# A change to a kernel

A Trainium2 kernel in raw Bass. Each change is traced through the code before it is run; then its result is given, and at the end why.

## The inputs

From the reference program:

~~~python
kernel_name = 'mk_cond_seq_d2_seqx_r4_0ed798'
~~~

The reference program's inputs, by name, type and shape:

~~~text
x: float32 [8, 512, 256]
itok_B_0_15: int32 [8]
itok_B_34_63: int32 [8]
fside_Bx16xSxS_0: float32 [8, 16, 512, 512]
mask_Bx1xSxS_bk0: bool [8, 1, 512, 512]
L0_cond_down_W: float32 [64, 256]
L0_cond_down_b: float32 [64]
L0_cond_up_W: float32 [256, 64]
L0_cond_up_b: float32 [256]
L0_cond_expert_W: float32 [16, 64, 64]
L0_cond_expert_b: float32 [16, 64]
L0_cond_domain_emb: float32 [16, 64]
L0_cond_ln_gamma: float32 [256]
L0_cond_ln_beta: float32 [256]
L1_cond_W_ada: float32 [256, 512]
L1_cond_b_ada: float32 [512]
L1_cond_Wq: float32 [256, 256]
L1_cond_bq: float32 [256]
L1_cond_Wk: float32 [256, 256]
L1_cond_bk: float32 [256]
L1_cond_Wv: float32 [256, 256]
L1_cond_bv: float32 [256]
L1_cond_Wo: float32 [256, 256]
L1_cond_bo: float32 [256]
L1_cond_W1: float32 [256, 1024]
L1_cond_b1: float32 [1024]
L1_cond_W2: float32 [1024, 256]
L1_cond_b2: float32 [256]
L1_cond_g2: float32 [256]
L1_cond_beta2: float32 [256]
~~~

## The kernel

This version passes the check below. Parts that the changes do not touch are left out, as marked.

~~~python
from contextlib import ExitStack
import numpy as np
import concourse.bass as bass
from concourse import mybir
F32 = mybir.dt.float32
BF16 = mybir.dt.bfloat16
I32 = mybir.dt.int32
U8 = mybir.dt.uint8
ALU = mybir.AluOpType
ACT = mybir.ActivationFunctionType
P = 128
B, S, D = 8, 512, 256
H, HD = 16, 16
A, E = 64, 16
F = 1024
EPS = 1e-5
CH = 256
NCH = B * S // CH
CT = D // P
FT = F // P
GH = 4
# ... lines 22 to 24 left out
KT = S // P
LAG = 3
PARTS = dict(q=(0, 1, 2, 0, 1, 2, 0, 1), k=(1, 2, 0, 2, 0, 1, 0, 1))
NB = 8
XR = 4
# ... lines 30 to 49 left out
VEC = {"bq": 0, "bk": 2, "g2": 4, "beta2": 6, "b1": 8, "down_b": 16, "freq": 17}
# ... lines 51 to 60 left out
    at = MID
    if m == NCH - 2:
        at = dict(wo=(10.0, 10.3), x2=11.6, st2=12.3, mv2=13.3, copy=14.0, hn=16.0, ht=17.3)
    if m == NCH - 1:
        at = dict(wo=(9.6, 10.0), x2=10.3, st2=10.6, mv2=11.0, copy=11.3, hn=12.0, ht=12.3)
    return absolute(at, m + 1)
def ffn_at(f):
    at, i = dict(FFN, hT=FFN["hT"] - TI), f + 2
    if f == NCH - 3:
        at = dict(at, w1=(0.3, 1.0, 2.0, 3.0, 5.0, 5.3, 10.6, 11.0), tanh=(2.3, 4.3, 7.0, 12.3),
                  gate=(3.3, 5.3, 8.0, 13.3), w2=(5.6, 8.0, 12.0, 15.3, 16.0, 16.6, 17.0, 18.0), out=19.3, store=20.0)
    if f == NCH - 2:
        i = f + 1
        at = dict(hT=18.3, w1=(19.0, 20.0, 20.3, 21.0, 24.0, 24.6, 25.0, 26.0), tanh=(21.3, 22.3, 25.6, 27.3),
                  gate=(22.3, 23.3, 26.3, 28.0), w2=(26.6, 27.6, 28.6, 30.3, 42.3, 42.6, 43.0, 43.3), out=44.3,
                  store=45.0)
    if f == NCH - 1:
        i = f + 1
        at = dict(hT=13.0, w1=(14.0, 14.3, 14.6, 15.0, 15.3, 15.6, 16.0, 16.3), tanh=(14.6, 15.3, 16.0, 16.6),
                  gate=(15.0, 15.6, 16.3, 17.0), w2=(17.3, 17.6, 18.0, 18.3, 18.6, 19.0, 19.3, 19.6), half=18.6, out=20.0,
                  store_half=20.0, store=21.0)
# ... lines 82 to 85 left out
def wait(eng, sem, value):
    if value <= 0:
        return
    eng.wait_ge(sem, value)
# ... lines 90 to 106 left out
def build(nc, x, x_t, t_tok, e_tok, bias, mask, downT, upT, up_b, experts, gamma, beta,
          w_ada, b_ada, wq, wk, wv, bv, wo, bo, w1, w2, b2, vecs, ident_in, out):
    x_v = x.rearrange("(c j p) d -> c p j d", j=2, p=P)
    xt_v = x_t.rearrange("(k p) (b t) -> b p k t", p=P, t=S)
# ... lines 111 to 119 left out
    emb_d = dram("emb_rows", (B, 2 * D), F32)
    with ExitStack() as ctx:
# ... lines 122 to 127 left out
        ident = sb("ident", [P, P])
        down_w = sb("down_w", [P, CT, P])
        fold = sb("fold", [A + 1, B, D])
        wq_s = sb("wq_s", [P, CT, D])
        wk_s = sb("wk_s", [P, CT, D])
# ... lines 133 to 138 left out
        bo_r = sb("bo_r", [P, D])
        bv_r = sb("bv_r", [P, D])
        b2_r = sb("b2_r", [P, D])
        vec = sb("vec", [P, 18])
        nbq = sb("nbq", [P, 2])
# ... lines 144 to 149 left out
        v_all = [sb(f"v_all{b}", [P, KT, HD + 2 * HD * H]) for b in range(2)]
        pT = [sb(f"pT{g}", [P, GH, KT, CH]) for g in range(2)]
        mx = sb("mx", [P, TI])
        xin = sb("xin", [P, 2, D])
        xT = sb("xT", [P, CT, S])
        xT1 = [sb(f"xT1{n}", [P, CT, CH]) for n in range(2)]
        h2 = sb("h2", [A + 1, S])
        mod = sb("mod", [P, 2 * D])
        xm = sb("xm", [P, 2, D])
        xs = sb("xs", [P, XR, 2, D])
# ... lines 160 to 163 left out
        mv1 = [sb(f"mv1{n}", [P, 2, 2]) for n in range(2)]
        rs0 = [sb(f"rs0{n}", [P, 2]) for n in range(2)]
        rs1 = [sb(f"rs1{n}", [P, 2]) for n in range(2)]
# ... lines 167 to 179 left out
        outb = sb("outb", [P, 2 * D])
# ... lines 181 to 185 left out
        pt0 = pT[0][:, :, :, :].rearrange("p h k q -> p (h k q)")
        w_ada_s = pt0[:, 0:1024].rearrange("p (j n) -> p j n", j=2)
        ew_all = pt0[0:A, 1024:1024 + B * (A + 2)].rearrange("p (b o) -> p b o", b=B)
        ew_fin = pt0[0:A, 1600:1600 + B * A].rearrange("p (b o) -> p b o", b=B)
        ew_t = pt0[0:A + 1, 2144:2144 + B * (A + 1)].rearrange("p (b o) -> p b o", b=B)
        ada_r = pt0[:, 2688:3200]
# ... lines 192 to 203 stand in the diff
        la, lb, lc = ps("la"), ps("lb"), ps("lc")
        def norm_bank(a):
            return sc[0] if a == 1 else la
        def q_bank(c):
# ... lines 208 to 220 left out
        def picks(what, part):
            at = slice(P * (part % 2), P * (part % 2 + 1))
            if what == "k":
                tile = stk[:, 0, 12:16, at] if part < 2 else stk[:, 1, 12:16, 0:P]
            else:
                tile = stq[:, 12:16, at] if part < 2 else stk[:, 1, 12:16, P:2 * P]
            return tile.rearrange("p h (s d) -> p h s d", d=HD)
        def stack_bank(what, h):
# ... lines 229 to 236 stand in the diff
            banks = {NCH - 1: (lc, sc[0], sc[1], tp[0]), NCH - 2: (lc, lb, lc, lb), NCH - 3: (lc, lb, lc, lc)}
            return banks.get(f, (lc, lc, lc, lc))[p]
        def w2_rows(f, j):
            return pv[:, 0:D] if f == NCH - 1 and j == 1 else la[:, j * D:(j + 1) * D]
# ... lines 241 to 246 left out
        names = """
            vec_in down_in ada_in up_in norm_in k_w_in q_w_in v_w_in b2_in wo_in w1_in w2_in expert0_in experts_in
            idx_ready setup_act setup_chain eff0 eff emb_sum emb_ready emb_out turned0 turned spread0
            spread fold_sum folded scaled w1_parts p_w1_sums a_w1_scaled d_w1 mask_in mask_ready masked
            sc_ready smax probs pt_ready copied_v copied_a pv_done x_in x1_in xt_in p_down
# ... lines 252 to 258 stand in the diff
        stk_in = [sem(f"stk_in{g}") for g in range(NG)]
        k_out = [[sem(f"k_out{e}{m}") for m in range(2)] for e in range(2)]
        q0_out = sem("q0_out")
        block = ctx.enter_context(nc.Block())
        @block.sync
        def _(sp):
            def load(sem_name, pairs):
                for dst, src in pairs:
                    sp.dma_start(dst, src).then_inc(s[sem_name], 16)
            def load_bias(n):
                wait(sp, s["pt_ready"], 2 * (n - NB) + 2)
                i, hh = n // H, n % H
                sp.dma_start(bias_s[:, n % NB, :, :], bias_v[(i // 2) * H + head_of(hh), i % 2]
                             ).then_inc(bias_in[n % NB], 16)
# ... lines 273 to 288 left out
            def store_early_keys(c, m):
                if m == 0:
                    sp.wait_ge(s["half_lo"], c + 1)
# ... lines 292 to 296 left out
            def load_queries(i, g):
# ... lines 298 to 301 left out
                for row, parts, _ in RUNS:
                    n = parts * HD
                    sp.dma_start(stq[row:row + n, GH * g:GH * g + GH, :],
                                 q_rows[i, g % 2, 0:n, GH * (g // 2):GH * (g // 2) + GH, :]).then_inc(stq_in[g], 16)
            def load_half_keys(b, g, e):
                wait(sp, s["sc_ready"], TI * (2 * b - 1) + TG * (g + 1))
                sp.wait_ge(k_out[e][g % 2], 32 * (b + 1))
                for row, parts, k0 in RUNS:
                    n = parts * HD
                    sp.dma_start(stk[row:row + n, e, GH * g:GH * g + GH, :],
                                 k_rows[2 * b + e, g % 2, k0 * HD:k0 * HD + n, GH * (g // 2):GH * (g // 2) + GH, :]
                                 ).then_inc(stk_in[g], 16)
            def load_keys(b, g):
# ... lines 315 to 328 stand in the diff
                sp.dma_start(mod[:, :], emb_d[b:b + 1].to_broadcast([P, 2 * D])).then_inc(s["mod_in"], 16)
            def load_expert(b, done):
                e = sp.value_load(idx_i[0:1, b:b + 1], min_val=0, max_val=E - 1)
                load(done, [(ew_all[:, b, :], experts[bass.ds(e, 1)].rearrange("e a o -> (e a) o"))])
            load("vec_in", [(e_i[:, :], e_tok.to_broadcast([P, B])), (t_i[:, :], t_tok.to_broadcast([P, B])),
                            (vec[:, :], vecs), (ident[:, :], ident_in)])
            load("down_in", [(down_w[:, :, 0:A], downT.rearrange("(c p) a -> p c a", p=P))])
            load_xt(0)
# ... lines 337 to 359 stand in the diff
            sp.dma_start(q_d[0, 0].rearrange("n p t -> p n t"), qb[:, :, 0:CH]).then_inc(q0_out, 16)
            load_mod(1)
            store_early_keys(0, 1)
# ... lines 363 to 375 left out
            def body(i, attn, prev, nxt, pre, qv, down):
                a, c = i + 2, i + 1
                AT = SP_AT
                def steps(t, at):
# ... lines 380 to 406 left out
                    for f in range(max(0, i - 2), min(i, NCH)):
                        when = ffn_at(f)
                        if f == NCH - 1 and at in (when["store_half"], when["store"]):
                            j = 0 if at == when["store_half"] else 1
                            if j == 0:
                                sp.wait_ge(s["d_out_half"], 1)
                            else:
                                sp.wait_ge(s["d_out"], f + 1)
                            sp.dma_start(out_v[f][:, j, :], outb[:, j * D:(j + 1) * D]
                                         ).then_inc(s["out_half_out"] if j == 0 else s["out_out"], 16)
                        elif at == when["store"]:
                            sp.wait_ge(s["d_out"], f + 1)
                            sp.dma_start(out_v[f], outb[:, :].rearrange("p (j n) -> p j n", j=2)
                                         ).then_inc(s["out_out"], 16)
# ... lines 421 to 423 left out
            sp.wait_ge(s["out_half_out"], 16)
            sp.wait_ge(s["out_out"], 16 * NCH)
        @block.gpsimd
        def _(pool):
            count = [0]
            def link(ins):
                count[0] += 1
                ins.then_inc(s["pool_chain"], 1)
# ... lines 432 to 456 stand in the diff
                pool.wait_ge(s["mask_ready"], i + 1)
                tile = bias_s[:, n % NB, :, :]
                pool.tensor_tensor(tile, mask_f[:, :, :], tile, ALU.subtract).then_inc(s["masked"], 1)
            def convert_mask(i):
                pool.wait_ge(s["mask_in"], 16 * (i + 1))
                wait(pool, s["masked"], H * i)
# ... lines 463 to 468 left out
            def inverse0(a):
                pool.wait_ge(s["d_mv0"], a + 1)
                wait(pool, s["d_mv1"], a - 1)
                rsqrt(mv0[a % 2][:, :, 1], rs0[a % 2][:, :]).then_inc(s["g_rs0"], 1)
            def inverse1(a):
                pool.wait_ge(s["d_mv1"], a + 1)
                wait(pool, s["d_xm"], a - 1)
                rsqrt(mv1[a % 2][:, :, 1], rs1[a % 2][:, :]).then_inc(s["g_rs1"], 1)
# ... lines 477 to 511 stand in the diff
                AT = POOL_AT
                for hh in range(H + 1):
                    if pre and hh == AT["rs0"]:
# ... lines 515 to 521 left out
                    if i > 0 and hh == (9 if i == NCH - 1 else AT["rs2"]):
# ... lines 523 to 527 left out
                        rows = x2s[m % 2][:, :].rearrange("p (j n) -> p j n", j=2)
# ... lines 529 to 534 left out
        def _(pe):
            def transposes(dst, src, done):
                for ct in range(CT):
                    for j in range(2):
                        last = pe.transpose(dst[:, ct * CH + j * P:ct * CH + (j + 1) * P],
                                            src[:, j, ct * P:(ct + 1) * P], ident[:, :])
                last.then_inc(s[done], 1)
            def adapter_down(b, ct):
# ... lines 543 to 549 stand in the diff
                pe.wait_ge(s["a_gelu"], a // 2 + 1)
# ... lines 551 to 558 stand in the diff
            def project(bank, w, c, mt):
                for ct in range(CT):
                    last = pe.matmul(bank[:, mt * CH:(mt + 1) * CH], w[:, ct, mt * P:(mt + 1) * P],
                                     xT1[c % 2][:, ct, :], start=(ct == 0), stop=(ct == CT - 1))
# ... lines 563 to 571 left out
            def values(c, j):
                for ct in range(CT):
                    last = pe.matmul(v_bank(c)[:, j * D:(j + 1) * D], xT1[c % 2][:, ct, j * P:(j + 1) * P],
# ... lines 575 to 593 stand in the diff
                last.then_inc(s[done], 1)
            def early_parts(m):
                order = (("k0", wk_s, 0), ("k1", wk_s, 1), ("q0", wq_s, 0))
                for what, w, c in order if m == 0 else (order[0], order[2], order[1]):
                    if m == 0 and what == "k0":
                        pe.wait_ge(s["k_w_in"], 16)
                        pe.wait_ge(s["a_xt1"], 1)
                        pe.wait_ge(s["emb_ready"], 1)
                    if m == 0 and what == "k1":
                        pe.wait_ge(s["a_xt1"], 2)
# ... lines 604 to 606 left out
                    if m == 1 and what == "q0":
                        pe.wait_ge(s["half_lo"], 1)
                    if m == 1 and what == "k1":
                        pe.wait_ge(s["half_lo"], 2)
# ... lines 611 to 613 left out
                    if m == 0:
                        last.then_inc(s["half_p"], 1)
                    else:
                        last.then_inc(s["p_q" if what == "q0" else "p_k"], 1)
            def stack(h):
# ... lines 619 to 625 left out
                last.then_inc(s["p_stack"], 1)
# ... lines 627 to 629 left out
            pe.wait_ge(s["down_in"], 16)
            pe.wait_ge(s["pool_chain"], 1)
            adapter_down(0, 0)
# ... lines 633 to 662 stand in the diff
            pe.wait_ge(s["picks_ready"], 1)
            pe.wait_ge(s["half_lo"], 3)
            stack(0)
            stack(1)
            def body(i, attn, prev, nxt, pre, qv, down):
                a, c = i + 2, i + 1
                AT = PE_AT
                def norm_steps(t):
                    if pre and t == AT["up"]:
                        wait(pe, s["a_xt1"], a)
                        wait(pe, s["d_out"], i - 2)
# ... lines 674 to 685 left out
                    if i == 0 and t == 3.0:
                        pe.wait_ge(s["d_stack"], 2)
                        pe.wait_ge(s["a_stack"], 2)
                        stack(3)
                        pe.wait_ge(s["d_q"], 1)
                    if i == 0 and t == 5.0:
                        pe.wait_ge(s["a_stack"], GH)
                    if i == 0 and t in (4.0, 5.0):
                        if t == 4.0:
                            pe.wait_ge(s["v_w_in"], 48)
                            pe.wait_ge(s["a_stack"], 3)
                        values(0, int(t) - 4)
                    late = (6.0, 6.6) if i == 0 else AT["v"]
                    if qv and t in late:
                        if t == late[0]:
                            pe.wait_ge(s["a_xt1"], c + 1)
# ... lines 702 to 732 left out
                def ffn_steps(f, at):
                    when = ffn_at(f)
                    if at in when["w1"]:
                        ft = when["w1"].index(at)
# ... lines 737 to 752 left out
                    if at in when["w2"]:
# ... lines 754 to 761 left out
                        rows = w2_rows(f, j)
# ... lines 763 to 825 left out
                def score(t):
                    hh, j = t // 2, t % 2
                    if i == 0 and t < TG:
                        pe.wait_ge(s["a_stack"], hh + 1)
                        pe.wait_ge(s["d_stack"], hh + 1)
# ... lines 831 to 835 left out
                    pe.matmul(sc[t % 2][:, :].rearrange("p (e k) -> p e k", e=2), stq[:, hh, j * P:(j + 1) * P],
                              stk[:, :, hh, :], start=True, stop=True).then_inc(s["sc_ready"], 1)
                def turn(n):
                    pe.wait_ge(s["probs"], n + 1)
                    wait(pe, s["copied_a" if on_act(n - 2) else "copied_v"], moved(n - 1, on_act(n - 2)))
                    if n == 1:
                        pe.wait_ge(s["a_stack"], GH)
# ... lines 843 to 857 left out
        def _(act):
            def adapter_gelu(b):
                act.wait_ge(s["p_down"], b + 1)
                wait(act, s["p_up"], 2 * b)
                act.activation(h2[0:A, :], lc[0:A, :], ACT.Gelu, bias=vec[0:A, VEC["down_b"]:VEC["down_b"] + 1]
                               ).then_inc(s["a_gelu"], 1)
            def copy_rows(a):
# ... lines 865 to 870 stand in the diff
                if part == 0:
                    act.wait_ge(s["p_q"], c + 1)
                    wait(act, s["q_out"], 32 * c)
# ... lines 874 to 877 left out
                else:
                    act.wait_ge(s["d_qr"], c + 1)
                    act.copy(qb[:, 1, :], q_bank(c)[:, :]).then_inc(s["a_q1"], 1)
            def keys(c, part):
                if part == 0:
# ... lines 883 to 885 left out
                    for mt in range(2):
                        cols = slice(mt * CH, (mt + 1) * CH)
                        last = act.activation(kb[c % 2][:, 0, cols], k_bank(c)[:, cols], ACT.Identity,
                                              bias=vec[:, VEC["bk"] + mt:VEC["bk"] + mt + 1])
                    last.then_inc(s["a_k0"], 1)
                else:
                    act.wait_ge(s["d_kr"], c + 1)
                    act.copy(kb[c % 2][:, 1, :], k_bank(c)[:, :]).then_inc(s["a_k1"], 1)
            def early_part(what, m, part):
                bank = early_bank(what, m)[:, 0:CH]
                dst = (qb if what == "q0" else kb[int(what[1])])[:, part, m * CH:(m + 1) * CH]
                u = ("k0", "k1", "q0").index(what) + 1
                if part == 0:
                    bias = nbq[:, m:m + 1] if what == "q0" else vec[:, VEC["bk"] + m:VEC["bk"] + m + 1]
                    if m == 0:
                        act.wait_ge(s["half_p"], u)
                        act.activation(dst, bank, ACT.Identity, bias=bias).then_inc(s["half_hi"], 1)
                    elif what == "q0":
                        act.wait_ge(s["p_q"], 1)
                        act.activation(dst, bank, ACT.Identity, bias=bias).then_inc(s["a_q0"], 1)
                    else:
                        act.wait_ge(s["p_k"], u)
                        act.activation(dst, bank, ACT.Identity, bias=bias).then_inc(s["a_k0"], 1)
                elif m == 0:
                    act.wait_ge(s["half_rest"], u)
                    act.copy(dst, bank).then_inc(s["half_mid"], 1)
                elif what == "q0":
                    act.wait_ge(s["d_qr"], 1)
                    act.copy(dst, bank).then_inc(s["a_q1"], 1)
                else:
                    act.wait_ge(s["d_kr"], u)
                    act.copy(dst, bank).then_inc(s["a_k1"], 1)
            def load(sem_name, pairs):
                for dst, src in pairs:
                    act.dma_start(dst, src).then_inc(s[sem_name], 16)
            def move_stack(what, h):
                act.wait_ge(s["p_stack"], h + 1)
                if what == "k":
                    ins = act.copy(stk[:, :, h, :], stack_bank("k", h).rearrange("p (c t) -> p c t", c=2))
# ... lines 925 to 948 stand in the diff
            early_part("k1", 0, 0)
            early_part("k0", 0, 1)
            early_part("q0", 0, 0)
# ... lines 952 to 961 left out
            def body(i, attn, prev, nxt, pre, qv, down):
# ... lines 963 to 991 left out
                def steps(t, at):
# ... lines 993 to 995 left out
                    if i == 0 and t in W1_AT["scale"]:
                        ct = W1_AT["scale"].index(t)
                        act.wait_ge(s["p_w1_sums"], 2)
                        act.activation(w1_s[:, ct, :], w1_s[:, ct, :], ACT.Identity,
                                       scale=vec[:, VEC["g2"] + ct:VEC["g2"] + ct + 1]).then_inc(s["a_w1_scaled"], 1)
# ... lines 1001 to 1016 left out
                def soften(t):
                    hh, j = t // 2, t % 2
# ... lines 1019 to 1035 left out
        def _(dve):
            counts = dict(setup_chain=0, pre_chain=0, mid_chain=0)
            def step(chain, ins):
                counts[chain] += 1
                ins.then_inc(s[chain], 1)
            def after(chain):
                wait(dve, s[chain], counts[chain])
            def su(ins):
                step("setup_chain", ins)
                after("setup_chain")
# ... lines 1046 to 1065 left out
            def turns_of_angles():
# ... lines 1067 to 1075 left out
                    su(dve.scalar_tensor_tensor(out=arg, in0=turns, scalar=-part, in1=arg, op0=ALU.mult, op1=ALU.add))
                su(dve.tensor_scalar(arg[:, B:2 * B], arg[:, B:2 * B], float(np.pi / 2), None, ALU.add))
                dve.tensor_scalar(sm[:, 11, :], arg, -PI_IN, PI_IN, ALU.max, ALU.min).then_inc(s["idx_ready"], 1)
            def gate_embedding():
# ... lines 1080 to 1090 stand in the diff
                badb = bad[0:A, b0:b1].unsqueeze(2).to_broadcast([A, n, A])
                su(dve.tensor_tensor(ew_all[:, b0:b1, 0:A + 1], ew_all[:, b0:b1, 0:A + 1], okb, ALU.mult))
                su(dve.tensor_tensor(ew_fin[:, b0:b1, :], ident[0:A, 0:A].unsqueeze(1).to_broadcast([A, n, A]),
                                     badb, ALU.mult))
                su(dve.tensor_tensor(ew_t[0:A, b0:b1, A], ew_all[:, b0:b1, A], ew_all[:, b0:b1, A + 1], ALU.add))
                dve.tensor_tensor(ew_fin[:, b0:b1, :], ew_fin[:, b0:b1, :], ew_all[:, b0:b1, 0:A], ALU.add
                                  ).then_inc(s[done], 1)
            def modulation():
                dve.wait_ge(s["emb_sum"], 1)
                dve.scalar_tensor_tensor(out=emb_s[:, 0:D], in0=tp[0][0:B, 0:D], scalar=1.0, in1=ada_r[0:B, 0:D],
# ... lines 1101 to 1112 stand in the diff
                    ins = dve.bn_stats(stats[:, j, :], rows[:, j * D:(j + 1) * D])
                step(chain, ins)
            def mean_var(chain, stats, mv, done):
                after(chain)
# ... lines 1117 to 1120 left out
            def scaled(bank, dst, scalar, op0, other, op1):
                for j in range(2):
                    last = dve.scalar_tensor_tensor(out=dst(j), in0=bank[:, j * D:(j + 1) * D], scalar=scalar(j),
                                                    in1=other, op0=op0, op1=op1)
# ... lines 1125 to 1137 stand in the diff
            def center(a):
                bank = norm_bank(a)
                dve.wait_ge(s["d_mv0"], a + 1)
                if a == 0:
                    dve.wait_ge(s["norm_in"], 32)
                step("pre_chain", scaled(bank, lambda j: bank[:, j * D:(j + 1) * D], lambda j: mv0[a % 2][:, j, 0:1],
                                         ALU.subtract, gamma_r[:, :], ALU.mult))
            def normalize(a):
                bank = norm_bank(a)
                dve.wait_ge(s["g_rs0"], a + 1)
                after("pre_chain")
                step("pre_chain", scaled(bank, lambda j: bank[:, j * D:(j + 1) * D], lambda j: rs0[a % 2][:, j:j + 1],
                                         ALU.mult, beta_r[:, :], ALU.add))
            def second_stats(a):
                row_stats("pre_chain", norm_bank(a), st[a % 2])
            def second_mean(a):
                mean_var("pre_chain", st[a % 2], mv1[a % 2], "d_mv1")
# ... lines 1155 to 1161 stand in the diff
                dve.wait_ge(s["g_rs1"], a + 1)
                after("pre_chain")
                if a > 1:
                    dve.wait_ge(s["p_xt1"], a)
                    dve.wait_ge(s["g_xs"], a)
# ... lines 1167 to 1172 stand in the diff
                    dve.wait_ge(s["a_q0"], c + 1)
                    for mt in range(2):
                        cols = slice(mt * CH, (mt + 1) * CH)
                        last = dve.scalar_tensor_tensor(out=bank[:, cols], in0=bank[:, cols], scalar=nbq[:, mt:mt + 1],
                                                        in1=qb[:, 0, cols], op0=ALU.add, op1=ALU.subtract)
                    last.then_inc(s["d_qr"], 1)
                else:
                    dve.wait_ge(s["a_q1"], c + 1)
                    dve.tensor_tensor(qb[:, 2, :], bank[:, :], qb[:, 1, :], ALU.subtract).then_inc(s["d_q"], 1)
            def key_parts(c, part):
                bank, b = k_bank(c), kb[c % 2]
# ... lines 1184 to 1191 left out
                else:
                    dve.wait_ge(s["a_k1"], c + 1)
                    dve.tensor_tensor(b[:, 2, :], bank[:, :], b[:, 1, :], ALU.subtract).then_inc(s["d_k"], 1)
            def early_rest(what, m):
                bank, u = early_bank(what, m)[:, 0:CH], ("k0", "k1", "q0").index(what) + 1
                hi = (qb if what == "q0" else kb[int(what[1])])[:, 0, m * CH:(m + 1) * CH]
                bias = nbq[:, m:m + 1] if what == "q0" else vec[:, VEC["bk"] + m:VEC["bk"] + m + 1]
                if m == 0:
                    dve.wait_ge(s["half_hi"], u)
# ... lines 1201 to 1206 left out
                last.then_inc(s["half_rest" if m == 0 else "d_qr" if what == "q0" else "d_kr"], 1)
            def early_low(what, m):
                bank, u = early_bank(what, m)[:, 0:CH], ("k0", "k1", "q0").index(what) + 1
                b, cols = qb if what == "q0" else kb[int(what[1])], slice(m * CH, (m + 1) * CH)
                if m == 0:
                    dve.wait_ge(s["half_mid"], u)
# ... lines 1213 to 1216 left out
                dve.tensor_tensor(b[:, 2, cols], bank, b[:, 1, cols], ALU.subtract
                                  ).then_inc(s["half_lo" if m == 0 else "d_q" if what == "q0" else "d_k"], 1)
            def move_stack(what, h):
                dve.wait_ge(s["p_stack"], h + 1)
                if what == "k":
                    ins = dve.tensor_copy(stk[:, :, h, :], stack_bank("k", h).rearrange("p (c t) -> p c t", c=2))
                else:
                    ins = dve.tensor_copy(stq[:, h, :], stack_bank("q", h))
                ins.then_inc(s["d_stack"], 1)
            def values(c):
# ... lines 1227 to 1234 stand in the diff
                                  bv_r[:, :].rearrange("p (h d) -> p h d", d=HD).unsqueeze(1).to_broadcast(
                                      [P, 2, H, HD]), ALU.add).then_inc(s["d_v"], 1)
            su(dve.memset(h2[A:A + 1, :], 1.0))
            su(dve.memset(ew_t[A:A + 1, :, 0:A], 0.0))
            su(dve.memset(ew_t[A:A + 1, :, A:A + 1], 1.0))
            dve.wait_ge(s["vec_in"], 64)
# ... lines 1241 to 1274 stand in the diff
            dve.tensor_copy(fold[:, 4:6, :].rearrange("p b d -> p (b d)"), lb[0:A + 1, :])
            dve.tensor_copy(fold[:, 6:8, :].rearrange("p b d -> p (b d)"), lc[0:A + 1, :]).then_inc(s["folded"], 1)
            early_rest("k0", 0)
# ... lines 1278 to 1479 left out
~~~

## The check

Each version is built for the chip and then run in the instruction-level simulator with its race detector on. The run must end, and the outputs must be finite and agree with the reference within bounds. A version can fail by a data race, a semaphore race, a deadlock, NaN or inf, wrong values, a read of memory that it has not written, or a refusal by the build. The simulator fills memory that was never written with NaN and refuses most reads of bytes that still belong to an earlier tile. The race detector takes semaphore waits and drains, with what follows from them, as order. Queue order serves between TensorE's matmuls and transposes, except in the row-tile case below; on another engine it does not order a compute instruction's write after an earlier compute instruction's read, whatever the distance. It also counts as data races, when nothing orders them, two engines on one PSUM bank and 32-partition quadrant, reads included; two matmuls from different row tiles of one tiling mode into one bank and quadrant; and two Pool instructions in which different Q7 cores both read or both write the same 16 partitions, the cores being counted from each operand's start partition. A wait on an engine's compute instruction covers its earlier compute instructions. Most reads of SBUF or PSUM bytes last written under another tensor's name are refused, padding included.

## Change 1, to the kernel above

~~~diff
--- before.py
+++ after.py
@@ -192,12 +192,14 @@
         emb_s = pt0[0:B, 3200:3712]
         sm = pt0[:, 3712:3968].rearrange("p (k n) -> p k n", n=2 * B)
         up_w = pT[1][0:A + 1, 0, 0, :]
-        emb0 = pT[1][:, 0, 1, :].rearrange("p (j n) -> p j n", j=2)
+        mod_t = pt0[:, 3968:4000]
+        xT_second = pT[1][:, 1, :, :].rearrange("p k q -> p (k q)").rearrange("p (c t) -> p c t", c=CT)
         spare = act_s[:, :, :].rearrange("p f n -> p (f n)")
         b1_diag = spare[:, 0:F].rearrange("p (f n) -> p f n", n=P)
         ones = spare[:, F:F + P]
         shift_w = spare[:, F + P:F + 3 * P].rearrange("p (c n) -> p c n", n=P)
         shift_c = spare[:, F + 3 * P:F + 3 * P + CT]
+        mod0 = spare[:, F + 4 * P:F + 8 * P]
         sc = [ps("sc0"), ps("sc1")]
         tp = [ps("tp0"), ps("tp1")]
         pv = ps("pv")
@@ -229,8 +231,6 @@
             if what == "k":
                 return (lb, lc)[h % 2][:, :]
             return (sc[1], tp[1], pv, tp[1])[h][:, CH * (h // 2):CH * (h // 2 + 1)]
-        def rows_in(a):
-            return outb[:, :] if a == 1 else xin[:, :, :].rearrange("p j n -> p (j n)")
         def rows_out(a):
             return hn if a == 1 else xm
         def w1_bank(f, p):
@@ -252,7 +252,7 @@
             a_gelu p_up d_x1 d_mv0 g_rs0 mod_in d_mv1 g_rs1 d_xm p_xt1 a_xt1 p_q p_k a_q0 a_q1 a_k0 a_k1
             d_qr d_kr d_q d_k p_v d_v g_xs q_out pre_chain mid_chain pool_chain
             d_recip a_wide p_rin a_rin d_ctx p_wo d_x2 a_x2 d_mv2 g_rs2 d_hn p_ht a_hT g_x2 p_w1 a_th d_act
-            p_w2 d_out p_w2_half d_out_half out_half_out out_out eff_parts emb0_ready emb0_sum half_p half_hi half_rest half_mid half_lo picks_ready p_stack a_stack d_stack""".split()
+            p_w2 d_out p_w2_half d_out_half out_half_out out_out eff_parts mod0_in gated v_zero modt_sum modt_ready half_p half_hi half_rest half_mid half_lo picks_ready p_stack a_stack d_stack""".split()
         s = {n: sem(n) for n in names}
         bias_in = [sem(f"bias_in{n}") for n in range(NB)]
         stq_in = [sem(f"stq_in{g}") for g in range(NG)]
@@ -315,14 +315,13 @@
                 load_half_keys(b, g, 0)
                 load_half_keys(b, g, 1)
             def load_x(a):
-                wait(sp, s["d_x1"], 1 if a == 2 else a if a > 2 else 0)
-                if a == 1:
-                    sp.dma_start(outb[:, :].rearrange("p (j n) -> p j n", j=2), x_v[a]).then_inc(s["x1_in"], 16)
-                else:
-                    sp.dma_start(xin[:, :, :], x_v[a]).then_inc(s["x_in"], 16)
+                wait(sp, s["d_x1"], a - 2)
+                sp.dma_start(xin[:, :, :], x_v[a]).then_inc(s["x_in"], 16)
             def load_xt(b):
-                wait(sp, s["p_down"], b)
-                sp.dma_start(xT[:, :, :], xt_v[b]).then_inc(s["xt_in"], 16)
+                if b > 1:
+                    sp.wait_ge(s["p_down"], b)
+                    sp.wait_ge(s["p_up"], 2)
+                sp.dma_start((xT_second if b == 1 else xT)[:, :, :], xt_v[b]).then_inc(s["xt_in"], 16)
             def load_mod(b):
                 sp.wait_ge(s["emb_out"], 16)
                 sp.wait_ge(s["d_xm"], 2 * b)
@@ -337,23 +336,24 @@
             load("up_in", [(up_w[0:A], upT), (up_w[A:A + 1], up_b)])
             sp.wait_ge(s["idx_ready"], 1)
             load_expert(0, "expert0_in")
-            load_x(0)
-            load_x(1)
             load("ada_in", [(w_ada_s, w_ada.rearrange("(c p) n -> p c n", p=P)),
                             (ada_r, b_ada.to_broadcast([P, 2 * D]))])
+            load_xt(1)
             for b in range(1, B):
                 load_expert(b, "experts_in")
-            load_xt(1)
             load_mask(0)
-            for n in range(4):
+            for n in range(3):
                 load_bias(n)
+            sp.wait_ge(s["emb_ready"], 1)
+            load("emb_out", [(emb_d, emb_s)])
+            load_bias(3)
             load("wo_in", [(wo_s[:, :, :], wo.rearrange("(c p) n -> p c n", p=P))])
             for n in range(4, NB):
                 load_bias(n)
             load_x(2)
+            sp.wait_ge(s["emb_out"], 16)
+            load("mod0_in", [(mod0, emb_d[0:1].to_broadcast([P, 2 * D]))])
             load("b2_in", [(b2_r[:, :], b2.to_broadcast([P, D]))])
-            sp.wait_ge(s["emb_ready"], 1)
-            load("emb_out", [(emb_d, emb_s)])
             store_early_keys(0, 0)
             store_early_keys(1, 0)
             sp.wait_ge(s["half_lo"], 3)
@@ -432,25 +432,12 @@
                 pool.wait_ge(s["pool_chain"], count[0])
             link(pool.memset(down_w[:, :, A:P], 0.0))
             link(pool.memset(powc[:, :], -0.5))
-            for b in range(2):
-                link(pool.memset(v_all[b][:, :, :], 0.0))
             link(pool.memset(stq[:, 12:16, :], 0.0))
             link(pool.memset(stk[:, :, 12:16, :], 0.0))
+            link(pool.memset(ones, 1.0))
             pool.wait_ge(s["vec_in"], 64)
-            rows = ident[:, :].rearrange("p (d e) -> p e d", e=8)[:, 0:GH, :]
-            for what in ("k", "q"):
-                for slot in range(8):
-                    ins = pool.tensor_copy(picks(what, PARTS[what][slot])[:, :, slot, :], rows)
-            ins.then_inc(s["picks_ready"], 1)
-            link(pool.memset(ones, 1.0))
             link(pool.tensor_tensor(shift_c, vec[:, VEC["beta2"]:VEC["beta2"] + CT],
                                     vec[:, VEC["g2"]:VEC["g2"] + CT], ALU.subtract))
-            for ct in range(CT):
-                pool.tensor_scalar(shift_w[:, ct, :], ones, shift_c[:, ct:ct + 1], 1.0, ALU.mult, ALU.mult)
-            for ft in range(FT):
-                ins = pool.tensor_scalar(b1_diag[:, ft, :], ident[:, :],
-                                         vec[:, VEC["b1"] + ft:VEC["b1"] + ft + 1], 1.0, ALU.mult, ALU.mult)
-            ins.then_inc(s["w1_parts"], 1)
             def mask_head(i, hh):
                 n = H * i + hh
                 pool.wait_ge(bias_in[n % NB], 16 * (n // NB + 1))
@@ -477,35 +464,46 @@
             def residual(a):
                 pool.wait_ge(s["d_xm"], a + 1)
                 wait(pool, s["d_x2"], a - XR + 1)
-                if a == 0:
-                    pool.wait_ge(s["v_w_in"], 48)
                 pool.tensor_tensor(xs[:, a % XR, :, :], rows_out(a)[:, :, :],
                                    bo_r[:, :].unsqueeze(1).to_broadcast([P, 2, D]), ALU.add).then_inc(s["g_xs"], 1)
+            def first_residuals():
+                pool.wait_ge(s["mod0_in"], 16)
+                pool.wait_ge(s["v_w_in"], 48)
+                pool.wait_ge(s["d_xm"], 2)
+                link(pool.tensor_tensor(mod0[:, D:2 * D], mod0[:, D:2 * D], bo_r[:, :], ALU.add))
+                for a in range(2):
+                    link(pool.tensor_tensor(xs[:, a, :, :], rows_out(a)[:, :, :],
+                                            mod0[:, 0:D].unsqueeze(1).to_broadcast([P, 2, D]), ALU.mult))
+                    pool.tensor_tensor(xs[:, a, :, :], xs[:, a, :, :],
+                                       mod0[:, D:2 * D].unsqueeze(1).to_broadcast([P, 2, D]), ALU.add
+                                       ).then_inc(s["g_xs"], 1)
             ok, bad = sm[:, 2, 0:B], sm[:, 3, 0:B]
-            def effective(b0, b1):
+            def effective(b0, b1, part):
                 n = b1 - b0
                 okb = ok[0:A, b0:b1].unsqueeze(2).to_broadcast([A, n, A + 1])
                 badb = bad[0:A, b0:b1].unsqueeze(2).to_broadcast([A, n, A])
+                if part == 1:
+                    pool.tensor_tensor(ew_t[0:A, b0:b1, A], ew_all[:, b0:b1, A], ew_all[:, b0:b1, A + 1], ALU.add
+                                       ).then_inc(s["eff"], 1)
+                    pool.tensor_tensor(ew_fin[:, b0:b1, :], ew_fin[:, b0:b1, :], ew_all[:, b0:b1, 0:A], ALU.add
+                                       ).then_inc(s["eff"], 1)
+                    return
                 pool.wait_ge(s["experts_in"], 16 * n)
                 pool.wait_ge(s["eff0"], 1)
                 link(pool.tensor_tensor(ew_all[:, b0:b1, 0:A + 1], ew_all[:, b0:b1, 0:A + 1], okb, ALU.mult))
                 link(pool.tensor_tensor(ew_fin[:, b0:b1, :], ident[0:A, 0:A].unsqueeze(1).to_broadcast([A, n, A]),
                                         badb, ALU.mult))
-                pool.tensor_tensor(ew_t[0:A, b0:b1, A], ew_all[:, b0:b1, A], ew_all[:, b0:b1, A + 1], ALU.add
-                                   ).then_inc(s["eff"], 1)
-                pool.tensor_tensor(ew_fin[:, b0:b1, :], ew_fin[:, b0:b1, :], ew_all[:, b0:b1, 0:A], ALU.add
-                                   ).then_inc(s["eff"], 1)
             inverse0(0)
             inverse0(1)
-            effective(1, B)
+            inverse1(0)
+            effective(1, B, 0)
+            inverse1(1)
+            effective(1, B, 1)
             convert_mask(0)
-            inverse1(0)
-            inverse1(1)
-            for hh in range(3):
+            for hh in range(4):
                 mask_head(0, hh)
-            residual(0)
-            residual(1)
-            for hh in range(3, NB):
+            first_residuals()
+            for hh in range(4, NB):
                 mask_head(0, hh)
             def body(i, attn, prev, nxt, pre, qv, down):
                 a, m = i + 2, i - 1
@@ -543,7 +541,7 @@
                 if ct == 0:
                     pe.wait_ge(s["xt_in"], 16 * (b + 1))
                     wait(pe, s["a_gelu"], b)
-                last = pe.matmul(lc[:, :], down_w[:, ct, :], xT[:, ct, :], start=(ct == 0), stop=(ct == CT - 1))
+                last = pe.matmul(lc[:, :], down_w[:, ct, :], (xT_second if b == 1 else xT)[:, ct, :], start=(ct == 0), stop=(ct == CT - 1))
                 if ct == CT - 1:
                     last.then_inc(s["p_down"], 1)
             def adapter_up(a):
@@ -551,8 +549,14 @@
                 for j in range(2):
                     at = (a % 2) * CH + j * P
                     last = pe.matmul(norm_bank(a)[:, j * D:(j + 1) * D], h2[:, at:at + P], fold[:, a // 2, :],
-                                     start=True, stop=True)
+                                     start=a > 1, stop=True)
                 last.then_inc(s["p_up"], 1)
+            def put_rows(a):
+                for j in range(2):
+                    at = a * CH + j * P
+                    for ct in range(CT):
+                        pe.matmul(norm_bank(a)[:, j * D + ct * P:j * D + (ct + 1) * P], xT[:, ct, at:at + P],
+                                  ident[:, :], start=(j == 0 and ct == 0), stop=False)
             def turn_rows(a):
                 pe.wait_ge(s["d_xm"], a + 1)
                 transposes(norm_bank(a), rows_out(a), "p_xt1")
@@ -575,19 +579,18 @@
                                      wv_s[:, ct, :], start=(ct == 0), stop=(ct == CT - 1))
                 if j == 1:
                     last.then_inc(s["p_v"], 1)
-            def first_embedding():
-                pe.wait_ge(s["ada_in"], 32)
-                pe.wait_ge(s["emb0_ready"], 1)
-                for j in range(2):
-                    last = pe.matmul(lb[:, :], emb0[:, j, :], w_ada_s[:, j, :], start=(j == 0), stop=(j == 1))
-                last.then_inc(s["emb0_sum"], 1)
             def embedding():
                 pe.wait_ge(s["ada_in"], 32)
-                pe.wait_ge(s["emb0_ready"], 1)
+                pe.wait_ge(s["gated"], 1)
                 for j in range(2):
                     last = pe.matmul(tp[0][0:B, :], sm[:, 15, j * B:(j + 1) * B], w_ada_s[:, j, :],
                                      start=(j == 0), stop=(j == 1))
                 last.then_inc(s["emb_sum"], 1)
+            def turn_modulation():
+                pe.wait_ge(s["emb_ready"], 1)
+                for k in range(4):
+                    last = pe.transpose(lb[:, k * B:(k + 1) * B], emb_s[:, k * P:(k + 1) * P], ident[0:B, 0:B])
+                last.then_inc(s["modt_sum"], 1)
             def turn_experts(b0, b1, done):
                 for b in range(b0, b1):
                     last = pe.transpose(pv[0:A, b * A:(b + 1) * A], ew_fin[:, b, :], ident[0:A, 0:A])
@@ -633,30 +636,32 @@
             adapter_down(0, 1)
             pe.wait_ge(s["eff0"], 1)
             turn_experts(0, 1, "turned0")
+            put_rows(0)
             pe.wait_ge(s["up_in"], 32)
             pe.wait_ge(s["spread0"], 1)
             fold_expert(0, tp[1], 0).then_inc(s["fold_sum"], 1)
             pe.wait_ge(s["folded"], 1)
             adapter_up(0)
+            put_rows(1)
             adapter_up(1)
-            first_embedding()
             embedding()
             adapter_down(1, 0)
             adapter_down(1, 1)
+            turn_modulation()
             pe.wait_ge(s["eff"], 2)
             turn_experts(1, B, "turned")
+            turn_rows(0)
             pe.wait_ge(s["spread"], 1)
             fold_expert(1, tp[1], 1)
             for b in range(2, 4):
                 fold_expert(b, sc[1], b % 2)
-            pe.wait_ge(s["mod_in"], 1)
+            pe.wait_ge(s["modt_ready"], 1)
             for b in range(4, 6):
                 fold_expert(b, lb, b % 2)
             pe.wait_ge(s["a_gelu"], 2)
             for b in range(6, 8):
                 last = fold_expert(b, lc, b % 2)
             last.then_inc(s["fold_sum"], 1)
-            turn_rows(0)
             turn_rows(1)
             early_parts(0)
             early_parts(1)
@@ -865,6 +870,14 @@
                 act.wait_ge(s["p_xt1"], a + 1)
                 wait(act, s["p_q"], a - 1)
                 wait(act, s["p_k"], a - 1)
+                if a < 2:
+                    act.wait_ge(s["modt_ready"], 1)
+                    for ct in range(CT):
+                        last = act.activation(xT1[a][:, ct, :], norm_bank(a)[:, ct * CH:(ct + 1) * CH], ACT.Identity,
+                                              scale=mod_t[:, ct * B:ct * B + 1],
+                                              bias=mod_t[:, (CT + ct) * B:(CT + ct) * B + 1])
+                    last.then_inc(s["a_xt1"], 1)
+                    return
                 act.copy(xT1[a % 2][:, :, :].rearrange("p c n -> p (c n)"), norm_bank(a)[:, :]
                          ).then_inc(s["a_xt1"], 1)
             def queries(c, part):
@@ -925,24 +938,43 @@
                 else:
                     ins = act.copy(stq[:, h, :], stack_bank("q", h))
                 ins.then_inc(s["a_stack"], 1)
+            act.wait_ge(s["pool_chain"], 1)
+            for b in range(2):
+                act.copy(v_all[b][:, :, :], down_w[:, 0, A:A + 1].unsqueeze(2).to_broadcast(
+                    [P, KT, HD + 2 * HD * H])).then_inc(s["v_zero"], 1)
             act.wait_ge(s["vec_in"], 64)
             load("norm_in", [(gamma_r[:, :], gamma.to_broadcast([P, D])), (beta_r[:, :], beta.to_broadcast([P, D]))])
+            act.wait_ge(s["pool_chain"], 4)
+            rows = ident[:, :].rearrange("p (d e) -> p e d", e=8)[:, 0:GH, :]
+            for what in ("k", "q"):
+                for slot in range(8):
+                    ins = act.copy(picks(what, PARTS[what][slot])[:, :, slot, :], rows)
+            ins.then_inc(s["picks_ready"], 1)
+            load("k_w_in", [(wk_s[:, :, :], wk.rearrange("(c p) n -> p c n", p=P))])
+            load("q_w_in", [(wq_s[:, :, :], wq.rearrange("(c p) n -> p c n", p=P))])
             adapter_gelu(0)
             act.wait_ge(s["idx_ready"], 2)
             act.activation(sm[:, 12, :], sm[:, 11, :], ACT.Sin).then_inc(s["setup_act"], 1)
             act.wait_ge(s["setup_act"], 1)
             act.activation(sm[:, 13, :], sm[:, 12, :], ACT.Exp, scale=-1.0).then_inc(s["setup_act"], 1)
-            load("k_w_in", [(wk_s[:, :, :], wk.rearrange("(c p) n -> p c n", p=P))])
-            load("q_w_in", [(wq_s[:, :, :], wq.rearrange("(c p) n -> p c n", p=P))])
             load("v_w_in", [(wv_s[:, :, :], wv.rearrange("(c p) n -> p c n", p=P)),
                             (bo_r[:, :], bo.to_broadcast([P, D])), (bv_r[:, :], bv.to_broadcast([P, D]))])
+            act.wait_ge(s["pool_chain"], 6)
+            for ct in range(CT):
+                act.activation(shift_w[:, ct, :], ones, ACT.Identity, scale=shift_c[:, ct:ct + 1])
+            for ft in range(FT):
+                ins = act.activation(b1_diag[:, ft, :], ident[:, :], ACT.Identity,
+                                     scale=vec[:, VEC["b1"] + ft:VEC["b1"] + ft + 1])
+            ins.then_inc(s["w1_parts"], 1)
+            adapter_gelu(1)
             act.wait_ge(s["q_w_in"], 16)
             wqf = wq_s[:, :, :].rearrange("p c n -> p (c n)")
             act.activation(wqf, wqf, ACT.Identity, scale=-0.25).then_inc(s["scaled"], 1)
-            adapter_gelu(1)
+            act.activation(sm[:, 13, :], sm[:, 12, :], ACT.Exp, scale=-1.0)
+            act.wait_ge(s["modt_sum"], 1)
+            act.copy(mod_t, lb[:, 0:4 * B]).then_inc(s["modt_ready"], 1)
             act.wait_ge(s["turned"], 1)
             act.copy(ew_t[0:A, 1:B, 0:A], pv[0:A, A:B * A].rearrange("p (b o) -> p b o", o=A)).then_inc(s["spread"], 1)
-            act.activation(sm[:, 13, :], sm[:, 12, :], ACT.Exp, scale=-1.0)
             copy_rows(0)
             copy_rows(1)
             early_part("k0", 0, 0)
@@ -1080,11 +1112,7 @@
                 dve.wait_ge(s["setup_act"], 2)
                 su(dve.tensor_scalar(sm[:, 14, :], sm[:, 13, :], 1.0, None, ALU.add))
                 su(dve.reciprocal(sm[:, 14, :], sm[:, 14, :]))
-                su(dve.tensor_tensor(sm[:, 15, :], sm[:, 12, :], sm[:, 14, :], ALU.mult))
-                for j in range(2):
-                    last = dve.tensor_scalar(emb0[:, j, :], ident[:, :], 0.0, sm[:, 15, j * B:j * B + 1],
-                                             ALU.mult, ALU.add)
-                last.then_inc(s["emb0_ready"], 1)
+                dve.tensor_tensor(sm[:, 15, :], sm[:, 12, :], sm[:, 14, :], ALU.mult).then_inc(s["gated"], 1)
             def effective(b0, b1, done):
                 n = b1 - b0
                 okb = ok[0:A, b0:b1].unsqueeze(2).to_broadcast([A, n, A + 1])
@@ -1101,12 +1129,6 @@
                                          op0=ALU.add, op1=ALU.add)
                 dve.tensor_tensor(emb_s[:, D:2 * D], tp[0][0:B, D:2 * D], ada_r[0:B, D:2 * D], ALU.add
                                   ).then_inc(s["emb_ready"], 1)
-            def first_modulation():
-                dve.wait_ge(s["emb0_sum"], 1)
-                dve.wait_ge(s["ada_in"], 32)
-                dve.scalar_tensor_tensor(out=mod[:, 0:D], in0=lb[:, 0:D], scalar=1.0, in1=ada_r[:, 0:D],
-                                         op0=ALU.add, op1=ALU.add)
-                dve.tensor_tensor(mod[:, D:2 * D], lb[:, D:2 * D], ada_r[:, D:2 * D], ALU.add).then_inc(s["mod_in"], 1)
             def row_stats(chain, rows, stats):
                 after(chain)
                 for j in range(2):
@@ -1125,13 +1147,14 @@
                 return last
             def add_residual(a):
                 dve.wait_ge(s["p_up"], a + 1)
-                if a == 1:
-                    dve.wait_ge(s["x1_in"], 16)
+                dve.wait_ge(s["x_in"], 16 * (a - 1))
+                dve.tensor_tensor(norm_bank(a)[:, :], norm_bank(a)[:, :], xin[:, :, :].rearrange("p j n -> p (j n)"),
+                                  ALU.add).then_inc(s["d_x1"], 1)
+            def first_stats(a):
+                if a < 2:
+                    dve.wait_ge(s["p_up"], a + 1)
                 else:
-                    dve.wait_ge(s["x_in"], 16 * max(a, 1))
-                dve.tensor_tensor(norm_bank(a)[:, :], norm_bank(a)[:, :], rows_in(a), ALU.add).then_inc(s["d_x1"], 1)
-            def first_stats(a):
-                dve.wait_ge(s["d_x1"], a + 1)
+                    dve.wait_ge(s["d_x1"], a - 1)
                 row_stats("pre_chain", norm_bank(a), st[a % 2])
             def first_mean(a):
                 mean_var("pre_chain", st[a % 2], mv0[a % 2], "d_mv0")
@@ -1155,7 +1178,7 @@
             def modulate(a):
                 bank = norm_bank(a)
                 dve.wait_ge(s["d_mv1"], a + 1)
-                dve.wait_ge(s["mod_in"], 16 * (a // 2) + 1)
+                dve.wait_ge(s["mod_in"], 16 * (a // 2))
                 step("pre_chain", scaled(bank, lambda j: bank[:, j * D:(j + 1) * D], lambda j: mv1[a % 2][:, j, 0:1],
                                          ALU.subtract, mod[:, 0:D], ALU.mult))
             def shift(a):
@@ -1167,6 +1190,14 @@
                 dst = rows_out(a)
                 scaled(norm_bank(a), lambda j: dst[:, j, :], lambda j: rs1[a % 2][:, j:j + 1],
                        ALU.mult, mod[:, D:2 * D], ALU.add).then_inc(s["d_xm"], 1)
+            def normalize_again(a):
+                dve.wait_ge(s["d_mv1"], a + 1)
+                dve.wait_ge(s["g_rs1"], a + 1)
+                bank, dst = norm_bank(a), rows_out(a)
+                for j in range(2):
+                    last = dve.tensor_scalar(dst[:, j, :], bank[:, j * D:(j + 1) * D], mv1[a][:, j, 0:1],
+                                             rs1[a][:, j:j + 1], ALU.subtract, ALU.mult)
+                last.then_inc(s["d_xm"], 1)
             def query_parts(c, part):
                 bank = q_bank(c)
                 if part == 0:
@@ -1227,8 +1258,8 @@
                 b = c // 2
                 dve.wait_ge(s["p_v"], c + 1)
                 wait(dve, s["pv_done"], 2 * NG * (b - 1))
-                if c == 0:
-                    dve.wait_ge(s["pool_chain"], 6)
+                if c % 2 == 0 and b < 2:
+                    dve.wait_ge(s["v_zero"], b + 1)
                 dst = v_all[b % 2][:, 2 * (c % 2):2 * (c % 2) + 2, HD:].rearrange("p j (h e) -> p j h e", e=2 * HD)
                 dve.tensor_tensor(dst[:, :, :, 0:HD],
                                   v_bank(c)[:, :].rearrange("p (j h d) -> p j h d", j=2, d=HD),
@@ -1241,34 +1272,29 @@
             indices()
             angles()
             turns_of_angles()
-            su(dve.tensor_scalar(nbq[:, :], vec[:, 0:2], -0.25, None, ALU.mult))
             dve.wait_ge(s["expert0_in"], 16)
             effective(0, 1, "eff0")
+            su(dve.tensor_scalar(nbq[:, :], vec[:, 0:2], -0.25, None, ALU.mult))
             dve.wait_ge(s["turned0"], 1)
             dve.tensor_copy(ew_t[0:A, 0, 0:A], pv[0:A, 0:A]).then_inc(s["spread0"], 1)
             dve.wait_ge(s["fold_sum"], 1)
             dve.tensor_copy(fold[:, 0, :], tp[1][0:A + 1, 0:D]).then_inc(s["folded"], 1)
-            gate_embedding()
-            add_residual(0)
             first_stats(0)
             first_mean(0)
-            add_residual(1)
+            gate_embedding()
+            center(0)
             first_stats(1)
             first_mean(1)
-            center(0)
-            center(1)
             normalize(0)
-            normalize(1)
             second_stats(0)
             second_mean(0)
-            first_modulation()
+            center(1)
+            normalize(1)
             second_stats(1)
             second_mean(1)
-            modulate(0)
-            modulate(1)
-            shift(0)
-            shift(1)
             modulation()
+            normalize_again(0)
+            normalize_again(1)
             dve.wait_ge(s["fold_sum"], 2)
             dve.tensor_copy(fold[:, 1, :], tp[1][0:A + 1, D:2 * D])
             dve.tensor_copy(fold[:, 2:4, :].rearrange("p b d -> p (b d)"), sc[1][0:A + 1, :])
~~~

### Trace

1. The diff, in order.
- Views: `emb0` goes; `mod_t` (pt0 columns 3968:4000), `xT_second` (pT[1], head slot 1) and `mod0` (spare 1536:2048) come. `rows_in` goes.
- Semaphores: `emb0_ready` and `emb0_sum` go; `mod0_in gated v_zero modt_sum modt_ready` come.
- SP: `load_x` loses its a=1 branch. `load_xt(1)` targets `xT_second` with no wait. The load order changes.
- Pool: the `v_all` memsets, picks, `shift_w` and `b1_diag` leave; `first_residuals` comes; `effective` splits in two.
- PE: `put_rows` writes la and sc[0], `adapter_up` uses `start=a > 1`, `turn_modulation` writes lb, `turn_rows(0)` moves earlier.
- ACT: takes over the zeroing, the picks and the w1 parts, and modulates during `copy_rows`.
- DVE: `first_modulation` goes, `normalize_again` comes, waits on `d_x1`, `mod_in` and `v_zero` change.

2. Extents. pT[0] holds 4*4*256 = 4096 columns, so `mod_t` ends at 4000, inside it, and `sm` ends at 3968. `xT_second` is 4*256 = 1024 columns = 2*512, apart from `up_w` at head 0, k 0. `shift_c` ends at 1410, before `mod0` at 1536. The declaration of `act_s` is left out; with FT = 8 and CH = 256 it would be 2048 columns. No overlap among these views.

3. Pool chain count. Links: down_w 1, powc 2, stq 3, stk 4, ones 5, shift_c 6. ACT waits 1 before reading `down_w[:, 0, A:A + 1]`, 4 before the picks, 6 before reading `ones` and `shift_c`. `ident` and `vec` are covered by ACT's `wait_ge(s["vec_in"], 64)`. All match.

4. `v_all`. ACT increments `v_zero` once per buffer; DVE waits `b + 1` at c = 0 and c = 2. The zeroing of v_all[0] and v_all[1] precedes the respective writes. Closed.

5. PSUM accumulation. `put_rows(0)` issues its first matmul with start=True on la. The Trainium skill's PSUM page says such a write clears the bits over the bank and the quadrants, and later ones overwrite where the bit is clear. The three other 128-column pieces set their own bits; `adapter_up(0)` with start=False then adds on all 512 columns. The same holds for sc[0]. The input is x turned by an identity, so the sum is x plus the adapter. DVE waits `p_up` a+1 before its statistics. Correct by these bits.

6. xT buffer reuse. `put_rows(1)` reads xT before `adapter_up(1)`. `load_xt(2)` waits `p_down` 2 and `p_up` 2, so the overwrite follows these reads. Closed by `sp.wait_ge(s["p_up"], 2)`.

7. The semaphore `xt_in`. Could one wait be met by either of two loads? SP issues `load_xt(0)`, then `up_in`, `sp.wait_ge(s["idx_ready"], 1)`, `load_expert(0, ...)`, `ada_in`, `load_xt(1)`. The old `load_xt` had `wait(sp, s["p_down"], b)`, so load 1 was issued only after PE had passed `pe.wait_ge(s["xt_in"], 16 * (b + 1))` for b = 0. The new function waits only under `if b > 1:`.
 Both DMAs increment `xt_in` by 16. PE's wait for b = 0 asks for 16.
 Does anything between them wait for load 0? `idx_ready` comes from DVE's index and angle work, which follows `dve.wait_ge(s["vec_in"], 64)`; part of `indices` and `angles` is left out, but their names and inputs (`e_i`, `t_i`, `vec`) have no use of xT, and no printed line there waits on `xt_in`. The value load reads `idx_i`. `ada_in` and `up_in` carry no waits. So loads 0 and 1 can be in flight together.
 Both go through SP, but the Trainium skill's DMA page says completion is not FIFO per issuing engine and that two DMAs in flight sharing a semaphore can fill each other's count. Value 16 can thus be made up partly by load 1 while xT is still incomplete. This stays open as a fault.

8. Is sharing elsewhere of this kind harmless? `vec_in` waits 64 for its four loads and `experts_in` waits 16*7 for all seven: totals, so no ambiguity. `x_in`: load_x(2) is first, and load_x(3) waits `d_x1` 1, which follows DVE's wait for 16. Bias loads have one semaphore per slot. Only `xt_in` takes an intermediate value of 16 from two unordered increments.

9. Mod path. emb_s gets `emb_ready`, SP stores it and waits `emb_out` 16, then loads `mod0`; Pool waits `mod0_in` 16. PE waits `emb_ready` for `turn_modulation`; ACT waits `modt_sum` and copies lb to `mod_t`; PE waits `modt_ready` before `fold_expert(4, lb, ...)`. Columns k*B hold scale for k = 0, 1 and shift for k = 2, 3, as `copy_rows` reads them. `mod` is now first written by load_mod(1), and `modulate(2)` waits 16. Consistent.

10. ACT's second Exp into sm[:, 13, :] moved up. DVE reads 13 before `gated`; PE waits `gated` in `embedding`, ahead of `adapter_down(1, ...)`, whose `p_down` 2 ACT waits in `adapter_gelu(1)`. Ordered.

11. Deadlock. SP's `emb_ready` wait needs DVE `modulation`, which needs `emb_sum` (ada_in, gated) and, before it, `g_rs0` 2. Pool gives `g_rs0` from `d_mv0` with no SP load in between. `g_rs1` 2 needs experts, loaded ahead of SP's wait. Pool's fourth head needs bias 3, issued after `emb_ready`, which needs no head. `first_residuals` needs `d_xm` 2, given by DVE without masks. No cycle in the printed lines.

12. Residual lifetime. `hn` and `mod0` are read before `g_xs` 2, and the masks for heads 4 and up follow on Pool, so the attention of chunk 0 and later writes to `hn` and `act_s` come after. Closed.

13. Weighing. Buffers, banks and counts hold. The one fault found is `xt_in`: PE's first wait for 16 can be met by either of two DMAs in flight, on the first trip of the program and on every build. The detector sees this as a wait that different increments can meet. The same gap also leaves the xT read unproved against load 0, a data race in consequence, but the semaphore ambiguity is the root. The forecast is a semaphore race on `xt_in`.

Verdict before the run: it fails with a semaphore race (chance of passing: 10 in 100).

### Result

The version failed with a semaphore race.

~~~text
SemaphoreRace: SP (I-77) increments semaphore 145:xt_in from 16 to 32 and is not ordered after PE (I-2799)'s wait for it >= 16, which can be met by SP (I-57) (incremented it to 16) and also by this update: on hardware the wait may pass after either.
~~~

## Why change 1 failed

Another version passed the same check. Against the failing version:

~~~diff
--- before.py
+++ after.py
@@ -252,7 +252,7 @@
             a_gelu p_up d_x1 d_mv0 g_rs0 mod_in d_mv1 g_rs1 d_xm p_xt1 a_xt1 p_q p_k a_q0 a_q1 a_k0 a_k1
             d_qr d_kr d_q d_k p_v d_v g_xs q_out pre_chain mid_chain pool_chain
             d_recip a_wide p_rin a_rin d_ctx p_wo d_x2 a_x2 d_mv2 g_rs2 d_hn p_ht a_hT g_x2 p_w1 a_th d_act
-            p_w2 d_out p_w2_half d_out_half out_half_out out_out eff_parts mod0_in gated v_zero modt_sum modt_ready half_p half_hi half_rest half_mid half_lo picks_ready p_stack a_stack d_stack""".split()
+            p_w2 d_out p_w2_half d_out_half out_half_out out_out eff_parts mod0_in gated xt_second_in v_zero modt_sum modt_ready half_p half_hi half_rest half_mid half_lo picks_ready p_stack a_stack d_stack""".split()
         s = {n: sem(n) for n in names}
         bias_in = [sem(f"bias_in{n}") for n in range(NB)]
         stq_in = [sem(f"stq_in{g}") for g in range(NG)]
@@ -321,7 +321,8 @@
                 if b > 1:
                     sp.wait_ge(s["p_down"], b)
                     sp.wait_ge(s["p_up"], 2)
-                sp.dma_start((xT_second if b == 1 else xT)[:, :, :], xt_v[b]).then_inc(s["xt_in"], 16)
+                sp.dma_start((xT_second if b == 1 else xT)[:, :, :], xt_v[b]
+                             ).then_inc(s["xt_second_in" if b == 1 else "xt_in"], 16)
             def load_mod(b):
                 sp.wait_ge(s["emb_out"], 16)
                 sp.wait_ge(s["d_xm"], 2 * b)
@@ -539,7 +540,10 @@
                 last.then_inc(s[done], 1)
             def adapter_down(b, ct):
                 if ct == 0:
-                    pe.wait_ge(s["xt_in"], 16 * (b + 1))
+                    if b == 1:
+                        pe.wait_ge(s["xt_second_in"], 16)
+                    else:
+                        pe.wait_ge(s["xt_in"], 16 * max(b, 1))
                     wait(pe, s["a_gelu"], b)
                 last = pe.matmul(lc[:, :], down_w[:, ct, :], (xT_second if b == 1 else xT)[:, ct, :], start=(ct == 0), stop=(ct == CT - 1))
                 if ct == CT - 1:
@@ -549,7 +553,7 @@
                 for j in range(2):
                     at = (a % 2) * CH + j * P
                     last = pe.matmul(norm_bank(a)[:, j * D:(j + 1) * D], h2[:, at:at + P], fold[:, a // 2, :],
-                                     start=a > 1, stop=True)
+                                     start=a > 1, stop=(a > 1 or j == 1))
                 last.then_inc(s["p_up"], 1)
             def put_rows(a):
                 for j in range(2):
~~~

`load_xt` now waits only under `if b > 1:`, so the second load goes out with no wait on `p_down`. Both `load_xt(0)` and `load_xt(1)` add 16 to `xt_in`, and PE's first wait in `adapter_down(0, 0)` asks for 16. The message gives SP I-57 as the update to 16 and SP I-77 as the one to 32, unordered with PE I-2799's wait for 16. Between the two loads SP's printed waits include `idx_ready` 1, and nothing there follows PE's wait or load 0's increment.

The kernel before had `wait(sp, s["p_down"], b)`. Load 1 thus followed `p_down` 1, which comes after PE's wait in `adapter_down(0, 0)`.

The repair counts load 1 on `xt_second_in`. `xt_in` then gets load 0 (16), load 2 (32) and the later ones, and each load from 2 on waits `p_down` b, so each wait has one possible source. That is a cure for the race. The changed `stop` flags have no part in curing this race.

The deciding rule is in the message and in the Trainium skill's DMA page: completion is not FIFO per issuing engine, and two DMAs in flight on one semaphore can fill each other's count. A chip can therefore let PE read an incomplete `xT`. Harm on a chip was not run.

The trace in hindsight. The forecast was right, and by the reported cause. Step 7 decided it: it set the lost `p_down` wait against the shared count of 16 and the page on DMA completion. It leaned on the left-out bodies of `indices` and `angles`; the message settles that nothing there orders load 1 after PE's wait.

Step 12 is false in "so the attention of chunk 0 and later writes to `hn` and `act_s` come after": `for hh in range(4): mask_head(0, hh)` precedes `first_residuals()`, so heads 0 to 3 are masked before it. The later writers of `hn` and `act_s` are left out too. Step 2's size of `act_s` was a guess. The passing version keeps this code, so the check found no fault there.

To carry over. When a change gives a second DMA its own buffer and drops the wait before it, check whether both loads still count on one semaphore with an intermediate wait. The dropped wait may also have been what kept the two increments apart.
